# A change to a kernel

A Trainium2 kernel in raw Bass. Each change is traced through the code before it is run; then its result is given, and at the end why.

## The inputs

The reference program's inputs, by name, type and shape:

~~~text
L0_attn_x: float32 [8, 512, 512]
L0_attn_w_attn: float32 [512, 1536]
L0_attn_b_attn: float32 [1536]
L0_attn_w_proj: float32 [512, 512]
L0_attn_b_proj: float32 [512]
L0_ffn_w_fc: float32 [2048, 512]
L0_ffn_w_proj: float32 [512, 2048]
~~~

## The kernel

This version passes the check below. Parts that the changes do not touch are left out, as marked.

~~~python
import numpy as np
from contextlib import ExitStack
import concourse.bass as bass
from concourse import mybir
BATCHES, T, E, HEADS = 8, 512, 512, 16
HD = E // HEADS
F = 4 * E
PARTS = 128
TB = T // PARTS
EC = E // PARTS
FC = F // PARTS
VW = 2 * HD + 1
# ... lines 13 to 16 left out
P_LIFT = 12 * float(np.log(2.0))
BIAS_UP = 16.0
ATTN_SCALE = float(E) ** -0.5
PROJ_K = ATTN_SCALE / S_UP
P_UP = 1.0 / (PROJ_K * BIAS_UP)
# ... lines 22 to 32 stand in the diff
MAGNITUDE_AT = {4: 3, 7: 0, 8: 1, 11: 2}
PIECE_ORDER = tuple(MAGNITUDE_AT.values())
PAIR_AT = {0: 4, 2: 5, 5: 6, 7: 7}
PAIR2_AT = {h: PAIRS + h - 4 for h in range(4, 4 + PAIRS)}
STEP_MAX = {8: 0, 9: 1, 10: 2, 11: 3, 12: 4, 13: 5}
# ... lines 38 to 43 left out
def general_plan(prev, here, nxt, setup):
    uses = []
    for u in range(FC):
        uses += [("shift", 0)] if here and u == SHIFT_AT else []
        uses += [("up", u)] if prev else []
# ... lines 49 to 51 left out
    for h in range(HEADS):
# ... lines 53 to 60 left out
N_FIRST = len(general_plan(False, False, True, False))
N_SETUP = len(general_plan(False, True, True, True))
# ... lines 63 to 65 left out
def score_plan(here, nxt):
    uses = [("max", h) for h in range(EARLY, HEADS)] + [("scores", 0)] if here else []
    for h in range(HEADS):
        if here and h + 1 < HEADS:
# ... lines 70 to 73 left out
def score_base(j):
    return 0 if isinstance(j, int) and j < 0 else 3 * EARLY + 3 * (2 * HEADS - len(STEP_MAX)) * j
# ... lines 76 to 81 left out
def general_bank(j, k):
    at = general_base(j) if isinstance(j, int) else N_FIRST + N_SETUP
    return (at + k) % 3
assert len(FIRST_MAX) + PAIRS_BEFORE == EARLY
def need(eng, semaphore, count):
    if not isinstance(count, int) or count > 0:
        eng.wait_ge(semaphore, count)
def build(nc, x, w_attn, b_attn, b_v, w_proj, b_proj, w_fc, w_down, rope, out):
# ... lines 90 to 93 left out
    HI, LO = 0, 1
    x_v = x.rearrange("(r p) e -> p r e", p=PARTS)
    out_v = out.rearrange("(r p) e -> r p e", p=PARTS)
    with ExitStack() as ctx:
        def sb(name, shape, dt):
            return ctx.enter_context(nc.sbuf_tensor(name, shape, dt))
        def sem(name):
            return ctx.enter_context(nc.semaphore(name))
# ... lines 102 to 104 left out
        t2T = sb("t2T", [PARTS, FC, E], f16)
        c_sum = sb("c_sum", [PARTS, E], f32)
# ... lines 107 to 110 left out
        ones32 = sb("ones32", [PARTS, PARTS], f32)
# ... lines 112 to 115 left out
        mask_rows = sb("mask_rows", [PARTS, T], f32)
        mhalf = sb("mhalf", [PARTS, TB], f32)
        qk = sb("qk", [PARTS, 2, HEADS, T], f16)
        v_sb = sb("v_sb", [PARTS, TB, HEADS, VW], f16)
        qkn = sb("qkn", [PARTS, 2, 4, T], f16)
        hT = sb("hT", [PARTS, 2, FC, T], f16)
        xT = sb("xT", [PARTS, 2, EC, T], f16)
        x2T = sb("x2T", [PARTS, 2, EC, T], f16)
        xo = sb("xo", [PARTS, TB, E], f32)
        xn = sb("xn", [PARTS, 2, E], f32)
        x1 = sb("x1", [PARTS, TB, E], f32)
# ... lines 127 to 132 stand in the diff
        m_f = sb("m_f", [HEADS * TB, PARTS], f32)
        m_half = sb("m_half", [HEADS * TB, 2, PARTS], f16)
        bn = sb("bn", [PARTS, 4, TB, 6], f32)
        mv = sb("mv", [PARTS, 4, TB, 2], f32)
        veps = sb("veps", [PARTS, 4, TB], f32)
# ... lines 138 to 140 left out
        h_negm = sb("h_negm", [PARTS, TB], f32)
# ... lines 142 to 153 left out
        len_piece = FC * E // PIECES
        stage = hT[:, :, :, :].rearrange("p a c t -> p (a c t)").bitcast(f32)
# ... lines 156 to 158 left out
        oT = hT[:, 1, 8:12, :].rearrange("p c t -> p (c t)").rearrange(
# ... lines 160 to 169 left out
        m_stage = acc[:, 0:PARTS]
        t16 = acc_add[:, :].bitcast(f16).rearrange("p (r e) -> p r e", r=2)
        below = acc[:, :].bitcast(f16).rearrange("p (r e) -> p r e", r=2)
        unused_out = x2T[:, 0, :, :].rearrange("p c t -> p (c t)")
        score = [ctx.enter_context(nc.psum_tensor(f"score{i}", [PARTS, 512], f32)) for i in range(3)]
        gen = [ctx.enter_context(nc.psum_tensor(f"gen{i}", [PARTS, 512], f32)) for i in range(3)]
# ... lines 176 to 182 stand in the diff
        wqk_in = [sem(f"wqk_in{c}") for c in range(EC)]
        wfc_in, wdown_in = ([sem(f"{n}{i}") for i in range(PIECES)] for n in ("wfc_in", "wdown_in"))
        stacked = [sem(f"stacked{g}") for g in range(4)]
        shift_rows = sem("shift_rows")
        stored = [sem(f"stored{i}") for i in range(2)]
        consts, rows_zero, ident_copy, k_rows = (
            sem(n) for n in ("consts", "rows_zero", "ident_copy", "k_rows"))
        wv_hi, wp_hi, rot_cross, rot_step, rot_done, wqk_hi = (
            sem(n) for n in ("wv_hi", "wp_hi", "rot_cross", "rot_step", "rot_done", "wqk_hi"))
        w_low, w_ready, bias_step, bias_cols = (sem(n) for n in ("w_low", "w_ready", "bias_step", "bias_cols"))
        v_proj, p_step = sem("v_proj"), sem("p_step")
        dve_half = sem("dve_half")
        g_sums, g_step, g_total, tern_half, tern_ready, sign_full, sign_drained = (
            sem(n) for n in ("g_sums", "g_step", "g_total", "tern_half", "tern_ready", "sign_full", "sign_drained"))
        c_full, c_ready = sem("c_full"), sem("c_ready")
        g_full, g_drained = sem("g_full"), sem("g_drained")
        s_full, s_drained = sem("s_full"), sem("s_drained")
        pv_full, pv_drained = sem("pv_full"), sem("pv_drained")
        down_full, down_drained = sem("down_full"), sem("down_drained")
        hsum_full, hsq_full = sem("hsum_full"), sem("hsq_full")
        xn_ready, xT_hi, v_hi, qk_hi, h_full, exp_full = (
            sem(n) for n in ("xn_ready", "xT_hi", "v_hi", "qk_hi", "h_full", "exp_full"))
        gelu_done = sem("gelu_done")
        oT_hi, y_full, y_ready, xn2_ready, x2T_hi, fin_ready = (
            sem(n) for n in ("oT_hi", "y_full", "y_ready", "xn2_ready", "x2T_hi", "fin_ready"))
        m_neg, m_hi, o_sums, o_recip, o_ready, x1_ready = (
            sem(n) for n in ("m_neg", "m_hi", "o_sums", "o_recip", "o_ready", "x1_ready"))
        bn_done = [sem(f"bn_done{i}") for i in range(4)]
        mv_done = [sem(f"mv_done{i}") for i in range(4)]
        ln_terms = [sem(f"ln_terms{i}") for i in range(4)]
        h_step, h_terms = sem("h_step"), sem("h_terms")
# ... lines 214 to 219 stand in the diff
                return PARTS * s
            return 512 + (PARTS * (tb - 1) if s == 0 else 384 if s == 2 else 512 + PARTS * (tb - 2))
        SCORE_W = (512, 512, 256)
        usual = (True, True, True, False)
        first = [(-1, False, False, True, False), (0, False, True, True, True), (1, *usual)]
# ... lines 225 to 234 left out
        def _(sp):
# ... lines 236 to 247 left out
            for i in PIECE_ORDER:
                if i < PIECES - 1:
                    sp.wait_ge(w_low, 1 + i + 2)
                per = FC // PIECES
# ... lines 252 to 255 left out
            sp.dma_start(qk[96:98, 1, :, :], t16[96:98, 0, :].unsqueeze(1).to_broadcast([2, HEADS, T])
                         ).then_inc(k_rows, 16)
            def iteration(j, prev, here, nxt, setup):
                G, g0 = general_plan(prev, here, nxt, setup), general_base(j)
                S, s0 = score_plan(here, nxt), score_base(j)
                if nxt and here:
                    row = TB * (j + 1) if isinstance(j, int) else sp.snap(TB * (j + 1))
                    need(sp, xn_ready, TB * (j + 1))
# ... lines 264 to 266 left out
                def load_down(i):
                    sp.wait_ge(tern_ready, FC // PIECES * (i + 1))
# ... lines 269 to 273 left out
                if here:
                    sp.wait_ge(g_drained, g0 + G["shift", 0] + 1)
                    for half in (HI, LO):
# ... lines 277 to 280 left out
                def store(tb):
                    row = TB * (j - 1) + tb if isinstance(j, int) else sp.snap(TB * (j - 1) + tb)
                    sp.wait_ge(out_ready, TB * (j - 1) + tb + 1)
                    sp.dma_start(out_v[bass.ds(row, 1), :, :].rearrange("r p e -> p (r e)"), xn[:, tb % 2, :]
                                 ).then_inc(stored[tb % 2], 16)
# ... lines 286 to 297 left out
                for g in range(4):
                    if g == 3 and here:
                        if prev:
                            sp.wait_ge(down_full, TB * j)
                        if setup:
                            sp.wait_ge(tern_ready, 2 * FC)
                        row = TB * j if isinstance(j, int) else sp.snap(TB * j)
                        sp.dma_start(xres, x_v[:, bass.ds(row, TB), :]).then_inc(xres_in, 16)
# ... lines 306 to 312 stand in the diff
                sp.wait_ge(half, 16 * 2 * BATCHES)
        @block.tensor
        def _(pe):
            pe.wait_ge(consts, CONSTS)
            pe.wait_ge(ident_copy, 3)
            def bias_columns():
                pe.wait_ge(bias_step, 2)
                for i in range(2 * EC):
                    mm = nc.tensor.matmul(down[:, i:i + 1], b_r1[:, PARTS * i:PARTS * (i + 1)], ones32[0:1, 0:1],
                                          start=True, stop=True)
                mm.then_inc(bias_cols, 1)
            def value_bias_projected():
# ... lines 325 to 327 left out
                for c in range(EC):
                    mm = nc.tensor.matmul(down[0:33, :], vb_cols[:, c, :], x1[:, c, :], start=(c == 0),
                                          stop=(c == EC - 1))
                mm.then_inc(v_proj, 1)
            def gamma_total(m):
# ... lines 333 to 335 left out
                nc.tensor.matmul(down[:, m:m + 1], ones32[:, :], gt[:, m:m + 1], start=True, stop=True
                                 ).then_inc(g_total, 1)
            def sign_turn(pair):
# ... lines 339 to 341 left out
                for k in range(2):
                    for c in range(EC):
                        at = E * k + PARTS * c
                        mm = nc.tensor.transpose(signs[:, at:at + PARTS], t16[:, k, PARTS * c:PARTS * (c + 1)],
                                                 ident16[:, :])
                mm.then_inc(sign_full, 1)
            def iteration(j, prev, here, nxt, setup):
                G, g0 = general_plan(prev, here, nxt, setup), general_base(j)
                S, s0 = score_plan(here, nxt), score_base(j)
                def claim(name, n):
                    k = G[name, n]
                    need(pe, g_drained, g0 + k - 2)
                    return gen[general_bank(j, k)]
                def drained(name, n):
                    pe.wait_ge(g_drained, g0 + G[name, n] + 1)
                def claim_score(use, i):
                    need(pe, s_drained, s0 + S[use] + i - 2)
                    return score[i]
                def turn(bank, block):
                    for c in range(EC):
                        mm = nc.tensor.transpose(bank[:, PARTS * c:PARTS * (c + 1)], block(c), ident32[:, :])
                    return mm
                def products(bank, pairs, start=True, stop=True):
                    for n, (a, b) in enumerate(pairs):
                        mm = nc.tensor.matmul(bank[:, :], a, b, start=(start and n == 0),
                                              stop=(stop and n == len(pairs) - 1))
                    return mm
                def up(u):
                    bank = claim("up", u)
                    cols = slice(PARTS * u, PARTS * (u + 1))
                    products(bank, [(t1T[:, c, cols], x2T[:, HI, c, :]) for c in range(EC)], stop=False)
                    if u == 0:
                        pe.wait_ge(g_drained, g0)
                    products(bank, [(t1T[:, c, cols], x2T[:, LO, c, :]) for c in range(EC)], start=False
                             ).then_inc(g_full, 1)
                def hidden_sums(u):
                    drained("up", u)
                    for half in (HI, LO):
                        for tb in range(TB):
                            first, final = u == 0 and half == HI, u == FC - 1 and half == LO
                            mm = nc.tensor.matmul(pv[:, H_SUM + tb:H_SUM + tb + 1],
                                                  hT[:, half, u, PARTS * tb:PARTS * (tb + 1)], ones16[:, 0:1],
                                                  start=first and tb == 0, stop=final, skip_group_check=True)
                    if u == FC - 1:
# ... lines 386 to 400 stand in the diff
                                                  start=(u == 0 and half == HI), stop=(u == FC - 1 and half == LO))
                    if part == 3:
                        mm.then_inc(down_full, 1)
                def max_pass(u, ahead=0, in_general=False):
                    if u % 4 == 0:
                        pe.wait_ge(stacked[u // 4], 192 * (j + ahead + 1))
                    for i, tbs in enumerate(((3,), (0, 2), (1,))):
# ... lines 408 to 411 left out
                        at = 0
                        for tb in tbs:
                            n = PARTS * (tb + 1)
                            mm = nc.tensor.matmul(bank[:, at:at + n], qk[0:96, 0, u, PARTS * tb:PARTS * (tb + 1)],
                                                  qk[0:96, 1, u, 0:n], start=(at == 0), stop=True,
                                                  skip_group_check=True)
                            at += n
                        mm.then_inc(g_full if in_general else s_full, 1)
                def scores(h):
                    def part(bank, at, s, t0, t1, start):
                        return nc.tensor.matmul(bank[:, at:at + t1 - t0], qk[0:98, 1, h, PARTS * s:PARTS * (s + 1)],
# ... lines 423 to 430 left out
                    for s in range(TB):
                        mm = part(bank, PARTS * s, s, PARTS * s, PARTS * (s + 1), False)
                    mm.then_inc(s_full, 1)
                    bank = claim_score(("scores", h), 1)
                    part(bank, 0, 0, PARTS, T, True)
                    part(bank, 384, 2, 3 * PARTS, T, False).then_inc(s_full, 1)
                    bank = claim_score(("scores", h), 2)
                    part(bank, 0, 1, 2 * PARTS, T, True).then_inc(s_full, 1)
                def weigh(h):
                    pe.wait_ge(s_drained, s0 + S["scores", h] + 3)
                    need(pe, pv_drained, HEADS * j + h)
                    if prev and here and h == SQUARES_AT:
                        square_sums()
                    for tb in range(TB):
                        for s in range(tb + 1):
                            for half in (HI, LO):
                                at = block_at(s, tb)
                                mm = nc.tensor.matmul(pv[:, VW * tb:VW * (tb + 1)],
                                                      probs[:, h % 2, half, at:at + PARTS], v_sb[:, s, h, :],
                                                      start=(s == 0 and half == HI), stop=(s == tb and half == LO))
                    mm.then_inc(pv_full, 1)
                def x_turn(tb):
                    pe.wait_ge(xn_ready, TB * (j + 1) + tb + 1)
                    bank = claim("xT", tb)
                    turn(bank, lambda c: xn[:, tb % 2, PARTS * c:PARTS * (c + 1)]).then_inc(g_full, 1)
                def values(tb):
                    if not here and tb == 0:
                        drained("xT", 3)
# ... lines 459 to 461 left out
                    products(bank, [(xT[:, a, c, rows], wa[:, b, c, cols]) for c in range(EC)
                                    for a, b in ((HI, HI), (HI, LO), (LO, HI))]
                             ).then_inc(g_full, 1)
                def queries_keys(g, which):
                    if (g, which) == (0, 0) and here:
                        drained("xT", 3)
                    bank = claim("qk", (g, which))
                    cols = slice(E * which + PARTS * g, E * which + PARTS * (g + 1))
                    products(bank, [(wa[:, a, c, cols], xT[:, b, c, :]) for c in range(EC)
                                    for a, b in ((HI, HI), (HI, LO), (LO, HI))]).then_inc(g_full, 1)
                def o_turn(tb):
                    if tb == 0:
                        pe.wait_ge(o_ready, HEADS * (j + 1))
                    bank = claim("oT", tb)
                    turn(bank, lambda c: xo[:, tb, PARTS * c:PARTS * (c + 1)]).then_inc(g_full, 1)
                def project(tb):
                    if setup and tb == 0:
                        pe.wait_ge(w_ready, 3)
                    if tb < 3:
                        pe.wait_ge(s_drained, s0 + S["scores", HEADS - 1] + tb + 1)
                    else:
                        pe.wait_ge(pv_drained, HEADS * (j + 1))
# ... lines 484 to 486 left out
                    products(bank, [(oT[:, tb % 2, HI, c, :], wp[:, b, c, :]) for c in range(EC) for b in (HI, LO)],
                             start=False, stop=False)
                    drained("oT", tb)
                    products(bank, [(oT[:, tb % 2, LO, c, :], wp[:, HI, c, :]) for c in range(EC)], start=False
                             ).then_inc(y_full, 1)
                def x2_turn(tb):
                    pe.wait_ge(xn2_ready, TB * j + tb + 1)
                    bank = claim("x2T", tb)
                    turn(bank, lambda c: xn[:, tb % 2, PARTS * c:PARTS * (c + 1)]).then_inc(g_full, 1)
                for u in range(FC):
                    if here and u == SHIFT_AT:
                        pe.wait_ge(s_drained, s0 + S["max", HEADS - 1] + 3)
                        bank = claim("shift", 0)
                        nc.tensor.transpose(bank[:, 0:PARTS], mx[:, :], ident32[:, :]).then_inc(g_full, 1)
                    if here and u == 0:
                        max_pass(MAX_AT[0])
                    if prev:
# ... lines 504 to 510 stand in the diff
                    if setup and u in PAIR_AT:
                        sign_turn(PAIR_AT[u])
                    if nxt and u in X_AT:
                        x_turn(X_AT[u])
# ... lines 515 to 522 stand in the diff
                    ffn_down(0, 2)
                    ffn_down(0, 3)
                    if not here:
                        square_sums()
                if nxt and not here:
# ... lines 528 to 531 left out
                for h in range(HEADS):
# ... lines 533 to 542 left out
                    pieces = DOWN_AT.get(h, ()) if prev else ()
                    if h:
                        for tb, part in pieces:
                            ffn_down(tb, part)
                    if here:
                        if h + 1 < HEADS:
# ... lines 549 to 564 left out
                if here:
# ... lines 566 to 573 left out
                    if setup:
                        pe.wait_ge(sign_drained, 2 * PAIRS)
                        for u in range(FC):
                            mm = nc.tensor.matmul(down[:, :], ones16[:, :], t2T[:, u, :], start=(u == 0),
                                                  stop=(u == FC - 1))
                        mm.then_inc(c_full, 1)
# ... lines 580 to 591 left out
        def _(act):
# ... lines 593 to 596 left out
            def iteration(j, prev, here, nxt, setup):
                G, g0 = general_plan(prev, here, nxt, setup), general_base(j)
# ... lines 599 to 605 left out
                def hidden(u):
                    bank = filled("up", u)
                    nc.scalar.activation(hT[:, HI, u, :], bank[:, :], ACT.Gelu, scale=gam[:, 0:1])
                    whole = nc.scalar.activation(bank[:, :], bank[:, :], ACT.Gelu, scale=gam[:, 0:1])
                    if not here:
                        whole.then_inc(gelu_done, 1)
                        if u >= 3:
                            act.wait_ge(sq_step, SQ_STEPS * (j - 1) + u - 2)
                        act.wait_ge(gelu_done, u + 1)
                        whole = nc.scalar.activation(xn[:, u % 2, :] if u else acc[:, :], bank[:, :], ACT.Square)
                    whole.then_inc(h_full, 1)
                def normalise(tb):
                    nc.scalar.activation(xn[:, tb % 2, :], xo[:, tb, :], ACT.Identity, bias=shift[:, LX, tb:tb + 1],
                                         scale=rstd[:, LX, tb:tb + 1]).then_inc(xn_ready, 1)
                def x_turned(tb):
                    high(xT[:, HI, :, PARTS * tb:PARTS * (tb + 1)], blocks(filled("xT", tb))).then_inc(xT_hi, 1)
                def values(tb):
                    bank = filled("v", tb)
                    if here and tb == 0:
                        act.wait_ge(pv_full, HEADS * (j + 1))
                    high(v_sb[:, tb, :, 0:HD], blocks(bank, HD)).then_inc(v_hi, 1)
                def queries_keys(g, which):
# ... lines 628 to 630 left out
                    if which == 0:
                        need(act, stacked[(g - 2) % 4], 192 * (j + 1 + (1 if g >= 2 else 0)))
                    high(qkn[:, g % 2, 1 + which, :], bank[:, :], bias=qk_bias[:, EC * which + g:EC * which + g + 1]
                         ).then_inc(qk_hi, 1)
                def exponents(h):
                    for i, n in enumerate(SCORE_W):
                        act.wait_ge(s_full, s0 + S["scores", h] + i + 1)
                        nc.scalar.activation(probs[:, h % 2, HI, 512 * i:512 * i + n], score[i][:, 0:n], ACT.Exp,
# ... lines 639 to 641 left out
                def final(tb):
                    act.wait_ge(ln_ready[LF], TB * (j - 1) + tb + 1)
                    nc.scalar.activation(xn[:, tb % 2, :], xn[:, tb % 2, :], ACT.Identity, bias=shift[:, LF, tb:tb + 1],
                                         scale=rstd[:, LF, tb:tb + 1]).then_inc(fin_ready, 1)
                def o_turned(tb):
                    high(oT[:, tb % 2, HI, :, :], blocks(filled("oT", tb))).then_inc(oT_hi, 1)
                def normalise_y(tb):
                    act.wait_ge(ln_ready[LP], TB * j + tb + 1)
                    need(act, x1_ready, TB * j + tb - 1)
# ... lines 651 to 653 left out
                def normalise2(tb):
                    if tb < 2 and prev:
                        act.wait_ge(stored[tb], 16 * 2 * j)
# ... lines 657 to 659 left out
                def x2_turned(tb):
                    high(x2T[:, HI, :, PARTS * tb:PARTS * (tb + 1)], blocks(filled("x2T", tb))).then_inc(x2T_hi, 1)
# ... lines 662 to 669 left out
                def sign_turned(pair):
                    act.wait_ge(sign_full, pair + 1)
                    if pair < PAIRS:
                        at = 2 * PARTS * pair
# ... lines 674 to 704 left out
                if nxt and not here:
                    for c in range(EC):
                        act.wait_ge(rot_done, c + 1)
                        high(wa[:, HI, c, 0:2 * E], rot1[:, c % 2, :], scale=W_UP).then_inc(wqk_hi, 1)
                        values(c)
                for h in range(HEADS):
                    if nxt and h in QK_AT:
                        queries_keys(*QK_AT[h])
                    if nxt and not here:
                        if h == 3:
                            act.wait_ge(wp_in, 16)
                            high(wp[:, HI, :, :], x1[:, :, :], scale=W_UP).then_inc(wp_hi, 1)
# ... lines 717 to 760 left out
        def _(dve):
# ... lines 762 to 768 left out
            def rotation(c):
# ... lines 770 to 773 left out
                V.tensor_tensor(rot1[:, c % 2, :].rearrange("p (a e) -> p a e", a=2),
                                wa_in[:, c, 0:2 * E].rearrange("p (a e) -> p a e", a=2), cos2, ALU.mult
                                ).then_inc(rot_step, 1)
            def rotated_low(c):
                dve.wait_ge(wqk_hi, c + 1)
                V.scalar_tensor_tensor(out=wa[:, LO, c, 0:2 * E], in0=rot1[:, c % 2, :], scalar=W_UP,
                                       in1=wa[:, HI, c, 0:2 * E], op0=ALU.mult, op1=ALU.subtract).then_inc(w_low, 1)
            def value_weights():
                dve.wait_ge(wv_hi, 1)
                for c in range(EC):
                    last_op = V.scalar_tensor_tensor(out=wa[:, LO, c, 2 * E:3 * E], in0=wa_in[:, c, 2 * E:3 * E],
                                                     scalar=W_UP, in1=wa[:, HI, c, 2 * E:3 * E],
                                                     op0=ALU.mult, op1=ALU.subtract)
# ... lines 787 to 791 left out
                V.tensor_tensor(b_r1.rearrange("p (a e) -> p a e", a=2), b_row.rearrange("p (a e) -> p a e", a=2),
                                c_row, ALU.mult).then_inc(bias_step, 1)
            def biases():
                dve.wait_ge(bias_step, 1)
                dve.wait_ge(rot_cross, 2 * EC + 2)
                V.tensor_tensor(b_r1, b_r1, b_r2, ALU.add).then_inc(bias_step, 1)
            def bias_ready():
                dve.wait_ge(bias_cols, 1)
                V.tensor_scalar(qk_bias[:, :], down[:, 0:2 * EC], W_UP, None, ALU.mult).then_inc(w_ready, 1)
            def projection_weights():
                dve.wait_ge(wp_hi, 1)
                for c in range(EC):
                    last_op = V.scalar_tensor_tensor(out=wp[:, LO, c, :], in0=x1[:, c, :], scalar=W_UP,
                                                     in1=wp[:, HI, c, :], op0=ALU.mult, op1=ALU.subtract)
                last_op.then_inc(w_ready, 1)
            def projection_bias():
                dve.wait_ge(v_proj, 1)
                V.scalar_tensor_tensor(out=pb_in[0:33, :], in0=down[0:33, :], scalar=ATTN_SCALE, in1=pb_in[0:33, :],
                                       op0=ALU.mult, op1=ALU.add).then_inc(p_step, 1)
                dve.wait_ge(p_step, 2)
                V.tensor_scalar(p_bias[:, :], pb_in, P_UP, None, ALU.mult).then_inc(p_step, 1)
                dve.wait_ge(p_step, 3)
                V.scalar_tensor_tensor(out=p_bias[32:33, :], in0=pb_in[32:33, :], scalar=P_UP,
                                       in1=p_bias[32:33, :], op0=ALU.mult, op1=ALU.subtract).then_inc(w_ready, 1)
            def iteration(j, prev, here, nxt, setup):
                G, g0 = general_plan(prev, here, nxt, setup), general_base(j)
# ... lines 818 to 822 left out
                def magnitude(m):
                    dve.wait_ge(g_sums, PIECES * (m + 1))
                    V.tensor_reduce(gt[:, m:m + 1], gs[:, PIECES * m:PIECES * (m + 1)], AX.X, ALU.add
                                    ).then_inc(g_step, 1)
                def thresholds(m):
                    s0 = 1 + 5 * m
                    dve.wait_ge(g_total, m + 1)
                    V.tensor_scalar(gam[:, m:m + 1], down[:, m:m + 1], 1.0 / (F * E), None, ALU.mult
                                    ).then_inc(g_step, 1)
                    dve.wait_ge(g_step, s0 + 1)
                    V.tensor_scalar(theta[:, m, 0:1], gam[:, m:m + 1], EPS_BIT, 0.5, ALU.add, ALU.mult
                                    ).then_inc(g_step, 1)
                    V.tensor_scalar(theta[:, m, 1:2], gam[:, m:m + 1], EPS_BIT, -0.5, ALU.add, ALU.mult
                                    ).then_inc(g_step, 1)
                    V.tensor_tensor(g_sq[:, m:m + 1], gam[:, m:m + 1], gam[:, m:m + 1], ALU.mult).then_inc(g_step, 1)
                    dve.wait_ge(g_step, s0 + 4)
                    if m == 1:
                        V.reciprocal(g_sq[:, 0:1], g_sq[:, 1:2]).then_inc(g_step, 1)
                        dve.wait_ge(g_step, s0 + 5)
                        V.tensor_scalar(c_fin[:, :], g_sq[:, 0:1], EPS_LN, None, ALU.mult).then_inc(g_step, 1)
                        dve.wait_ge(g_step, s0 + 6)
                def ternary(pair):
                    for k in range(2):
                        m, u = divmod(2 * pair + k, FC)
# ... lines 847 to 859 left out
                def hidden_low(u):
                    dve.wait_ge(h_full, FC * (j - 1) + u + 1)
                    low(hT[:, LO, u, :], bank_of("up", u)[:, :], hT[:, HI, u, :]).then_inc(g_drained, 1)
                def maxima(u, ahead=0, in_general=False):
# ... lines 864 to 868 left out
                    for i, tbs in enumerate(((3,), (0, 2), (1,))):
                        bank = bank_of("next max", 3 * u + i) if in_general else score[i]
                        at = 0
                        for tb in tbs:
                            n = PARTS * (tb + 1)
                            part = bank[:, at:at + n]
                            op = V.tensor_tensor_reduce(part, part, mask_rows[:, T - n:T], 1.0, -3.0e38, ALU.add,
                                                        ALU.max, mx[:, TB * u + tb:TB * u + tb + 1])
                            at += n
                        op.then_inc(g_drained if in_general else s_drained, 1)
                def halve_maxima():
                    bank = bank_of("shift", 0)
                    dve.wait_ge(g_full, g0 + G["shift", 0] + 1)
                    V.tensor_scalar(m_f[:, :], bank[0:HEADS * TB, 0:PARTS], -1.0 / ROW_UP, P_LIFT * S_UP / ROW_UP,
                                    ALU.mult, ALU.add).then_inc(m_neg, 1)
                    dve.wait_ge(m_neg, j + 1)
                    V.tensor_copy(m_half[:, HI, :], m_f[:, :]).then_inc(m_hi, 1)
                    dve.wait_ge(m_hi, j + 1)
                    low(m_half[:, LO, :], m_f[:, :], m_half[:, HI, :]).then_inc(g_drained, 1)
                def moments(ln, tb):
                    V.tensor_scalar(negm[:, ln, tb:tb + 1], bn[:, ln, tb, 1:2], bn[:, ln, tb, 4:5], -0.5,
                                    ALU.add, ALU.mult)
# ... lines 891 to 893 left out
                def x_moments(tb):
                    if tb == 0:
                        dve.wait_ge(x_in, 16 * (j + 2))
                    V.bn_stats(bn[:, LX, tb, :], xo[:, tb, :]).then_inc(bn_done[LX], 1)
                    dve.wait_ge(bn_done[LX], TB * (j + 1) + tb + 1)
                    moments(LX, tb)
                    if tb == TB - 1:
# ... lines 901 to 916 stand in the diff
                                           in1=h_msq[:, :], op0=ALU.mult, op1=ALU.subtract).then_inc(h_step, 1)
                    dve.wait_ge(h_step, 3 * (j - 1) + 3)
                    V.tensor_scalar(e_fin[:, :], h_var[:, :], EPS_BIT, c_fin[:, 0:1], ALU.add, ALU.mult
                                    ).then_inc(h_terms, 1)
                def final(tb):
                    n = TB * (j - 1) + tb
                    dve.wait_ge(down_full, n + 1)
# ... lines 924 to 932 stand in the diff
                def final_terms(tb):
                    n = TB * (j - 1) + tb
                    if tb == 0:
                        dve.wait_ge(h_terms, j)
                    dve.wait_ge(mv_done[LF], n + 1)
                    V.tensor_tensor(veps[:, LF, tb:tb + 1], mv[:, LF, tb, 1:2], e_fin[:, tb:tb + 1], ALU.add
                                    ).then_inc(ln_terms[LF], 1)
                def x_low(tb):
                    dve.wait_ge(xT_hi, TB * (j + 1) + tb + 1)
                    cols = slice(PARTS * tb, PARTS * (tb + 1))
                    low(xT[:, LO, :, cols], blocks(bank_of("xT", tb)), xT[:, HI, :, cols]).then_inc(g_drained, 1)
# ... lines 944 to 947 left out
                def qk_low(g, which):
                    dve.wait_ge(qk_hi, 8 * (j + 1) + 2 * g + which + 1)
                    V.scalar_tensor_tensor(out=qkn[:, g % 2, 3 * which, :], in0=bank_of("qk", (g, which))[:, :],
                                           scalar=qk_bias[:, EC * which + g:EC * which + g + 1],
                                           in1=qkn[:, g % 2, 1 + which, :], op0=ALU.add, op1=ALU.subtract
                                           ).then_inc(g_drained, 1)
                def probs_low(h):
                    for i, n in enumerate(SCORE_W):
                        dve.wait_ge(exp_full, 48 * j + 3 * h + i + 1)
                        at = 512 * i
                        low(probs[:, h % 2, LO, at:at + n], score[i][:, 0:n], probs[:, h % 2, HI, at:at + n]
                            ).then_inc(s_drained, 1)
                def head_output(h):
                    n = HEADS * j + h
                    dve.wait_ge(pv_full, n + 1)
                    res = pv[:, 0:VW * TB].rearrange("p (b w) -> p b w", b=TB)
                    V.reciprocal(r_sum[:, h % 2, :], res[:, :, HD]).then_inc(o_recip, 1)
                    pairs = bass.AP(pv, 0, [[512, PARTS], [VW, TB], [1, HD], [HD + 1, 2]])
                    V.tensor_reduce(oA[:, h % 2, :, :], pairs, AX.X, ALU.add).then_inc(pv_drained, 1)
# ... lines 967 to 970 left out
                    V.tensor_tensor(xo[:, :, HD * h:HD * (h + 1)], oA[:, h % 2, :, :],
                                    r_sum[:, h % 2, :].unsqueeze(2).to_broadcast([PARTS, TB, HD]), ALU.mult
                                    ).then_inc(o_ready, 1)
                def o_low(tb):
                    dve.wait_ge(oT_hi, TB * j + tb + 1)
                    low(oT[:, tb % 2, LO, :, :], blocks(bank_of("oT", tb)), oT[:, tb % 2, HI, :, :]
                        ).then_inc(g_drained, 1)
                def y_moments(tb):
# ... lines 979 to 984 left out
                    terms(LP, slice(tb, tb + 1), EPS_LN / PROJ_K ** 2, None, ALU.add)
                def first_sum(tb):
# ... lines 987 to 990 left out
                    V.tensor_tensor(x1[:, tb, :], y_sb[:, tb % 2, :], xres[:, tb, :], ALU.add).then_inc(x1_ready, 1)
# ... lines 992 to 996 left out
                    terms(L1, slice(tb, tb + 1), 1.0 + EPS_BIT, EPS_LN * EPS_BIT, ALU.mult, ALU.add)
                def x2_low(tb):
                    dve.wait_ge(x2T_hi, TB * j + tb + 1)
                    cols = slice(PARTS * tb, PARTS * (tb + 1))
                    low(x2T[:, LO, :, cols], blocks(bank_of("x2T", tb)), x2T[:, HI, :, cols]).then_inc(g_drained, 1)
                for u in range(FC):
# ... lines 1003 to 1008 left out
                    if prev:
                        hidden_low(u)
                    if nxt and u < TB:
                        x_moments(u)
                    if nxt and not here and u == X_NORM_AT:
                        rotation(0)
# ... lines 1015 to 1031 stand in the diff
                        dve.wait_ge(rot_step, c + 1)
                        dve.wait_ge(rot_cross, 2 * c + 2)
                        V.tensor_tensor(rot1[:, c % 2, :], rot1[:, c % 2, :], rot2[:, c % 2, :], ALU.add
                                        ).then_inc(rot_done, 1)
                        if c >= 1:
# ... lines 1037 to 1044 left out
                for h in range(HEADS):
# ... lines 1046 to 1051 left out
                    if nxt and not here and h in FIRST_MAX:
                        maxima(FIRST_MAX[h], 1)
                    if nxt and not here and h == 3:
                        projection_weights()
                    if nxt and not here and h == 6:
# ... lines 1057 to 1071 stand in the diff
                    if setup and h == 2:
                        thresholds(1)
                    if setup and h + 1 in PAIR2_AT:
                        ternary(PAIR2_AT[h + 1])
                if nxt and not here:
# ... lines 1077 to 1081 left out
                if prev and not here:
                    final(3)
                    final_moments(3)
                    final_terms(3)
                if here:
# ... lines 1087 to 1090 left out
                    if prev:
                        final(3)
                        final_moments(3)
                        final_terms(3)
# ... lines 1095 to 1114 left out
                if setup:
                    dve.wait_ge(c_full, 1)
                    V.tensor_copy(c_sum[:, :], down[:, :]).then_inc(c_ready, 1)
            run(dve, iteration)
        @block.gpsimd
        def _(pool):
            P = nc.gpsimd
# ... lines 1122 to 1125 left out
            const(P.memset(ident32[:, :], 0.0))
            const(P.memset(mask_rows[:, :], 0.0))
            const(P.memset(m_stage, 0.0))
            const(P.memset(ones16[:, :], 1.0))
            const(P.memset(ones32[:, :], 1.0))
            const(P.memset(lift[:, :], BIAS_UP))
            const(P.memset(mhalf[:, :], -0.5))
            const(P.memset(mx[:, :], 0.0))
            const(P.memset(t16[:, 0, :], ROW_UP))
            const(P.memset(v_sb[:, :, :, HD:HD + 1], 1.0))
            P.memset(row_stage, 0.0).then_inc(rows_zero, 1)
            pool.wait_ge(consts, 3)
            const(P.affine_select(out=ident32[:, :], in_=ident32[:, :], compare_op=ALU.not_equal, fill=1.0, base=0,
                                  pattern=[[-1, PARTS]], channel_multiplier=1))
            const(P.affine_select(out=mask_rows[:, 3 * PARTS:T], in_=mask_rows[:, 3 * PARTS:T], compare_op=ALU.is_ge,
                                  fill=NEG, base=0, pattern=[[-1, PARTS]], channel_multiplier=1))
            const(P.affine_select(out=m_stage, in_=m_stage, compare_op=ALU.is_ge, fill=NEG, base=0,
                                  pattern=[[1, PARTS]], channel_multiplier=-1))
            assert n_const[0] == CONSTS
            def crossed(out, w, n):
# ... lines 1146 to 1148 left out
                for k in range(2):
                    sin = s2[:, :, k].unsqueeze(1).to_broadcast([n, 2, E // 2])
                    P.tensor_tensor(o2[:, :, :, k], w2[:, :, :, 1 - k], sin, ALU.mult).then_inc(rot_cross, 1)
# ... lines 1152 to 1160 left out
            def iteration(j, prev, here, nxt, setup):
                G, g0 = general_plan(prev, here, nxt, setup), general_base(j)
                S, s0 = score_plan(here, nxt), score_base(j)
                def power(ln, tbs, terms_n, n):
                    pool.wait_ge(ln_terms[ln], terms_n)
                    width = tbs.stop - tbs.start
                    P.tensor_tensor(rstd[:, ln, tbs], veps[:, ln, tbs], mhalf[:, 0:width], ALU.pow
                                    ).then_inc(ln_pow[ln], 1)
                    pool.wait_ge(ln_pow[ln], n)
                    P.tensor_tensor(shift[:, ln, tbs], negm[:, ln, tbs], rstd[:, ln, tbs], ALU.mult
# ... lines 1171 to 1174 left out
                def squares(u):
                    if not here:
                        if u:
                            pool.wait_ge(h_full, FC * (j - 1) + u + 1)
                            if u >= 2:
                                pool.wait_ge(sq_step, SQ_STEPS * (j - 1) + u - 1)
# ... lines 1181 to 1196 stand in the diff
                        pool.wait_ge(g_step, 5 * m + 4)
                    if n >= 2:
                        pool.wait_ge(tern_ready, n - 1)
                    P.tensor_scalar(below[:, n % 2, :], stage[:, E * u:E * (u + 1)], theta[:, m, 1:2], None,
                                    ALU.is_lt).then_inc(tern_half, 1)
                def finish(tb):
                    n = TB * (j - 1) + tb
                    pool.wait_ge(fin_ready, n + 1)
                    P.tensor_tensor(xn[:, tb % 2, :], xn[:, tb % 2, :], x1[:, tb, :], ALU.add).then_inc(out_ready, 1)
                for u in range(FC):
                    if prev:
# ... lines 1208 to 1216 left out
                if setup:
                    for n in range(FC, 2 * FC):
                        under(n)
                if prev:
# ... lines 1221 to 1233 left out
def rope_table():
    freqs = (np.float32(THETA) ** (-(np.arange(0, HD, 2, dtype=np.float32) / np.float32(HD)))).astype(np.float32)
    angle = np.outer(np.arange(HEADS, dtype=np.float32), freqs).astype(np.float32)
# ... lines 1237 to 1239 left out
def kernel(L0_attn_x, L0_attn_w_attn, L0_attn_b_attn, L0_attn_w_proj, L0_attn_b_proj, L0_ffn_w_fc, L0_ffn_w_proj):
    import concourse.bacc as bacc
    from concourse.bass_utils import run_bass_kernel_spmd
    arrays = {
        "x": np.ascontiguousarray(L0_attn_x).reshape(BATCHES * T, E),
        "w_attn": np.ascontiguousarray(L0_attn_w_attn),
        "b_attn": np.ascontiguousarray(L0_attn_b_attn).reshape(1, 3 * E),
        "b_v": np.ascontiguousarray(np.asarray(L0_attn_b_attn)[2 * E:].reshape(EC, PARTS).T),
# ... lines 1248 to 1255 left out
    out = nc.dram_tensor("out", (BATCHES * T, E), mybir.dt.float32, kind="ExternalOutput").ap()
    build(nc, *args, out)
    result = run_bass_kernel_spmd(nc, [arrays], core_ids=[0])
    return result.results[0]["out"].reshape(BATCHES, T, E)
~~~

## The check

Each version is built for the chip and then run in the instruction-level simulator with its race detector on. The run must end, and the outputs must be finite and agree with the reference within bounds. A version can fail by a data race, a semaphore race, a deadlock, NaN or inf, wrong values, a read of memory that it has not written, or a refusal by the build. The simulator fills memory that was never written with NaN and refuses most reads of bytes that still belong to an earlier tile.

## Change 1, to the kernel above

~~~diff
--- before.py
+++ after.py
@@ -22,11 +22,11 @@
 EPS_LN, EPS_BIT = 1e-5, 1e-6
 NEG = -1.0e30
 QK_AT = {1: (0, 0), 2: (0, 1), 3: (1, 0), 4: (1, 1), 7: (2, 0), 8: (2, 1), 11: (3, 0), 12: (3, 1)}
-DOWN_AT = {0: [(1, 0)], 5: [(1, 1), (1, 2)], 6: [(1, 3)], 9: [(2, 0), (2, 1)], 10: [(2, 2), (2, 3)],
-           13: [(3, 0), (3, 1)], 14: [(3, 2), (3, 3)]}
-FINAL_AT = {8: 1, 12: 2}
-SQUARES_AT = 6
-FINISH_AT = {6: 0, 9: 1, 13: 2}
+DOWN_AT = {0: [(1, 0)], 5: [(1, 1), (1, 2)], 6: [(1, 3)], 11: [(2, 0), (2, 1)], 12: [(2, 2), (2, 3)],
+           14: [(3, 0), (3, 1)], 15: [(3, 2), (3, 3)]}
+FINAL_AT = {13: 2}
+SQUARES_AT = 9
+FINISH_AT = {10: 0, 11: 1, 14: 2}
 FIRST_MAX = {8: 0, 11: 1}
 PAIRS = FC // 2
 PAIRS_BEFORE = PAIRS // 2
@@ -127,6 +127,7 @@
         probs = sb("probs", [PARTS, 2, 2, 1280], f16)
         acc = sb("acc", [PARTS, T], f32)
         acc_add = sb("acc_add", [PARTS, T], f32)
+        acc_sum = sb("acc_sum", [PARTS, T], f32)
         oA = sb("oA", [PARTS, 2, TB, HD], f32)
         r_sum = sb("r_sum", [PARTS, 2, TB], f32)
         mx = sb("mx", [PARTS, PARTS], f32)
@@ -176,7 +177,7 @@
         pv = ctx.enter_context(nc.psum_tensor("pv", [PARTS, 512], f32))
         down = ctx.enter_context(nc.psum_tensor("down", [PARTS, 512], f32))
         y_banks = (*score, pv)
-        SQ_STEPS = 3 * FC
+        SQ_STEPS = 4 * FC
         H_SUM, H_SQ = 264, 268
         x_in, xres_in = sem("x_in"), sem("xres_in")
         wv_in, wp_in, rope_in, rows_in = sem("wv_in"), sem("wp_in"), sem("rope_in"), sem("rows_in")
@@ -214,6 +215,7 @@
         ln_pow = [sem(f"ln_pow{i}") for i in range(4)]
         ln_ready = [sem(f"ln_ready{i}") for i in range(4)]
         sq_step, out_ready = sem("sq_step"), sem("out_ready")
+        centred = sem("centred")
         signs = down[:, :].bitcast(f16)
         def block_at(s, tb):
             if s == tb:
@@ -306,7 +308,7 @@
                     if nxt:
                         stack(g)
                     if prev:
-                        for tb in ((), (0, 1), (2,), (3,))[g]:
+                        for tb in ((), (0,), (1, 2), (3,))[g]:
                             store(tb)
             run(sp, iteration)
             for half in stored:
@@ -386,15 +388,18 @@
                         mm.then_inc(hsum_full, 1)
                 def square_sums():
                     pe.wait_ge(sq_step, SQ_STEPS * j if here else SQ_STEPS * (j - 1) + FC - 1)
-                    for tb in range(TB):
-                        mm = nc.tensor.matmul(pv[:, H_SQ + tb:H_SQ + tb + 1], acc[:, PARTS * tb:PARTS * (tb + 1)],
-                                              ones32[:, 0:1], start=True, stop=True)
+                    for at, of in ((H_SUM, acc_sum), (H_SQ, acc))[0 if here else 1:]:
+                        for tb in range(TB):
+                            mm = nc.tensor.matmul(pv[:, at + tb:at + tb + 1], of[:, PARTS * tb:PARTS * (tb + 1)],
+                                                  ones32[:, 0:1], start=True, stop=True)
                     mm.then_inc(hsq_full, 1)
                 def ffn_down(tb, part):
                     if isinstance(j, int) and j == 1 and (tb, part) == (0, 0):
                         pe.wait_ge(c_ready, 1)
                     if part == 0:
                         need(pe, down_drained, TB * (j - 1) + tb)
+                    if tb == 0 and here:
+                        drained("up", 4 * part + 3)
                     for u in range(4 * part, 4 * part + 4):
                         for half in (HI, LO):
                             mm = nc.tensor.matmul(down[:, :], hT[:, half, u, PARTS * tb:PARTS * (tb + 1)], t2T[:, u, :],
@@ -504,7 +509,7 @@
                         if u == 0:
                             pe.wait_ge(x2T_hi, TB * j)
                         up(u)
-                        if u >= 2:
+                        if u >= 2 and not here:
                             hidden_sums(u - 2)
                     if here and u and u in MAX_AT:
                         max_pass(MAX_AT[u])
@@ -515,8 +520,9 @@
                 if prev:
                     ffn_down(0, 0)
                     ffn_down(0, 1)
-                    hidden_sums(FC - 2)
-                    hidden_sums(FC - 1)
+                    if not here:
+                        hidden_sums(FC - 2)
+                        hidden_sums(FC - 1)
                 if here:
                     scores(0)
                 if prev:
@@ -901,16 +907,15 @@
                         dve.wait_ge(mv_done[LX], TB * (j + 2))
                         terms(LX, slice(0, TB), EPS_LN, None, ALU.add)
                 def hidden_mean():
-                    dve.wait_ge(hsum_full, j)
-                    if not here:
-                        dve.wait_ge(hsq_full, j)
+                    if here:
+                        dve.wait_ge(pv_full, HEADS * j + SQUARES_AT + 1)
+                    else:
+                        dve.wait_ge(hsum_full, 1)
+                    dve.wait_ge(hsq_full, j)
                     V.tensor_scalar(h_negm[:, :], pv[:, H_SUM:H_SUM + TB], -1.0 / F, None, ALU.mult
                                     ).then_inc(h_step, 1)
                     dve.wait_ge(h_step, 3 * (j - 1) + 1)
                 def hidden_variance():
-                    if here:
-                        dve.wait_ge(pv_full, HEADS * j + SQUARES_AT + 1)
-                    dve.wait_ge(hsq_full, j)
                     V.tensor_tensor(h_msq[:, :], h_negm[:, :], h_negm[:, :], ALU.mult).then_inc(h_step, 1)
                     dve.wait_ge(h_step, 3 * (j - 1) + 2)
                     V.scalar_tensor_tensor(out=h_var[:, :], in0=pv[:, H_SQ:H_SQ + TB], scalar=1.0 / F,
@@ -924,9 +929,20 @@
                     need(dve, stored[tb % 2], 16 * (2 * (j - 1) + tb // 2))
                     V.scalar_tensor_tensor(out=xn[:, tb % 2, :], in0=c_sum[:, :], scalar=h_negm[:, tb:tb + 1],
                                            in1=down[:, :], op0=ALU.mult, op1=ALU.add).then_inc(down_drained, 1)
+                def drain(tb):
+                    need(dve, stored[tb % 2], 16 * (2 * (j - 1) + tb // 2))
+                    dve.wait_ge(down_full, TB * (j - 1) + tb + 1)
+                    V.tensor_copy(xn[:, tb % 2, :], down[:, :]).then_inc(down_drained, 1)
+                def centre(tb):
+                    dve.wait_ge(down_drained, TB * (j - 1) + tb + 1)
+                    V.scalar_tensor_tensor(out=xn[:, tb % 2, :], in0=c_sum[:, :], scalar=h_negm[:, tb:tb + 1],
+                                           in1=xn[:, tb % 2, :], op0=ALU.mult, op1=ALU.add).then_inc(centred, 1)
                 def final_moments(tb):
                     n = TB * (j - 1) + tb
-                    dve.wait_ge(down_drained, n + 1)
+                    if here and tb == 0:
+                        dve.wait_ge(centred, j)
+                    else:
+                        dve.wait_ge(down_drained, n + 1)
                     V.bn_stats(bn[:, LF, tb, :], xn[:, tb % 2, :]).then_inc(bn_done[LF], 1)
                     dve.wait_ge(bn_done[LF], n + 1)
                     moments(LF, tb)
@@ -1015,17 +1031,20 @@
                         rotation(1)
                     if nxt and u in X_AT:
                         x_low(X_AT[u])
-                if prev:
+                if prev and not here:
                     hidden_mean()
-                    if not here:
-                        hidden_variance()
+                    hidden_variance()
                 if here:
                     probs_low(0)
-                if prev:
+                if prev and here:
+                    drain(0)
+                if prev and not here:
                     final(0)
                     final_moments(0)
-                    if not here:
-                        final_terms(0)
+                    final_terms(0)
+                    final(1)
+                    final_moments(1)
+                    final_terms(1)
                 if nxt and not here:
                     value_weights()
                     for c in range(EC):
@@ -1057,15 +1076,22 @@
                         projection_bias()
                     if prev and h in FINAL_AT:
                         final(FINAL_AT[h])
-                    if prev and here and h == SQUARES_AT:
-                        hidden_variance()
-                        final_terms(0)
                     if here:
                         if nxt and h in STEP_MAX:
                             maxima(STEP_MAX[h], 1, in_general=True)
                         if h + 1 < HEADS:
                             probs_low(h + 1)
+                        if prev and h == SQUARES_AT:
+                            hidden_mean()
+                            hidden_variance()
                         head_output(h)
+                    if prev and here and h == SQUARES_AT:
+                        final(1)
+                        centre(0)
+                        final_moments(0)
+                        final_terms(0)
+                        final_moments(1)
+                        final_terms(1)
                     if prev and h in FINAL_AT:
                         final_moments(FINAL_AT[h])
                         final_terms(FINAL_AT[h])
@@ -1181,16 +1207,20 @@
                             P.tensor_tensor(acc[:, :], acc[:, :], xn[:, u % 2, :], ALU.add).then_inc(sq_step, 1)
                         return
                     pool.wait_ge(g_drained, g0 + G["up", u] + 1)
-                    n = SQ_STEPS * (j - 1) + 3 * u
+                    n = SQ_STEPS * (j - 1) + 4 * u
                     if u:
                         pool.wait_ge(sq_step, n)
-                    whole = acc_add if u else acc
-                    P.tensor_tensor(whole[:, :], hT[:, HI, u, :], hT[:, LO, u, :], ALU.add).then_inc(sq_step, 1)
-                    pool.wait_ge(sq_step, n + 1)
-                    P.tensor_tensor(whole[:, :], whole[:, :], whole[:, :], ALU.mult).then_inc(sq_step, 1 if u else 2)
-                    if u:
+                        P.tensor_tensor(acc_add[:, :], hT[:, HI, u, :], hT[:, LO, u, :], ALU.add).then_inc(sq_step, 1)
+                        pool.wait_ge(sq_step, n + 1)
+                        P.tensor_tensor(acc_sum[:, :], acc_sum[:, :], acc_add[:, :], ALU.add).then_inc(sq_step, 1)
                         pool.wait_ge(sq_step, n + 2)
+                        P.tensor_tensor(acc_add[:, :], acc_add[:, :], acc_add[:, :], ALU.mult).then_inc(sq_step, 1)
+                        pool.wait_ge(sq_step, n + 3)
                         P.tensor_tensor(acc[:, :], acc[:, :], acc_add[:, :], ALU.add).then_inc(sq_step, 1)
+                    else:
+                        P.tensor_tensor(acc_sum[:, :], hT[:, HI, u, :], hT[:, LO, u, :], ALU.add).then_inc(sq_step, 1)
+                        pool.wait_ge(sq_step, n + 1)
+                        P.tensor_tensor(acc[:, :], acc_sum[:, :], acc_sum[:, :], ALU.mult).then_inc(sq_step, 3)
                 def under(n):
                     m, u = divmod(n, FC)
                     if u == 0:
~~~

### Trace

1. Inventory of the hunks, in order.
 - Constants: DOWN_AT moves tb 2 to h=11, 12 and tb 3 to h=14, 15. FINAL_AT keeps only tb 2, at 13. SQUARES_AT is 9, FINISH_AT is 10, 11, 14.
 - New SBUF `acc_sum`, 2 KiB per partition. SQ_STEPS becomes 64. New semaphore `centred`.
 - SP: store order becomes (), (0), (1,2), (3).
 - PE: `square_sums` also fills pv[H_SUM..] from `acc_sum`. `ffn_down` gains a drained wait. `hidden_sums` runs only when not here.
 - DVE: `hidden_mean` moves to h=9 when here. New `drain` and `centre`. `final_moments(0)` waits on `centred`. The last iteration takes tb 1 early.
 - Pool: `squares` also keeps `acc_sum`, in four steps.

2. Pool counts. With n = 64(j-1)+4u, u=0 increments 1 and then 3, reaching n+4. For u=1 it waits n, then each of four operations increments by one behind waits n+1, n+2, n+3, reaching n+4. At u=15 the end is 64(j-1)+64 = 64j, which is PE's `SQ_STEPS * j`. In the last iteration (j=8) the base is 64*7, and the seven iterations j=1..7 supplied exactly that.

3. Is `acc_sum` read before it is written? Its first write is at u=0, and the add at u=1 waits n=4 first. In the last iteration the slice `[0 if here else 1:]` drops the `acc_sum` entry, so nothing reads it there.

4. Could Pool overwrite `acc_sum` or `acc` in j+1 while PE still reads j's? Pool u=0 waits `g_drained` past "up" 0 of j+1. DVE drains that bank after PE filled it, and PE issues `up(0)` after the older `square_sums`. The Trainium skill on TensorE states that matmuls start and complete in program order. Ordered.

5. pv. The heads use columns 0..259 and the sums 264..271. `square_sums` in weigh(9) follows `need(pe, pv_drained, HEADS * j + h)`, so head 8 has been read out. Each sum is a single matmul with start=True. The skill's PSUM page says this clears has_written bits over the bank, not data. No accumulation is open there, and the following `weigh` groups start afresh. DVE reads the sums after `pv_full >= 16j+10` and `hsq_full >= j`. PE next writes pv after `pv_drained` 16j+10, which comes in `head_output(9)`, issued after both hidden functions. No overlap in the bank.

6. Waits lost with `hidden_sums`. Its `drained("up", u)` had put every hT block ahead of `ffn_down`. Now `if tb == 0 and here: drained("up", 4 * part + 3)` waits for blocks 3, 7, 11, 15; later tb follow on PE. `hidden_low` waits `h_full`, so HI from ACT is covered as well as LO. When not here, `hidden_sums` reaches u=13 in the loop and 15 before parts 2 and 3. `hsum_full` now rises only once, and the wait is `hsum_full, 1`: consistent.

7. Did the old `hidden_sums` also guard pv after `project(3)`? The first pv write is now weigh(0), behind `s_drained` for scores 0. That needs this iteration's exponents on ACT and `probs_low(0)` on DVE, both queued after any reads of y from the previous iteration. The skill calls both queues strict FIFO. Closed by that wait.

8. down bank, j=1. drain(0) waits `down_full >= 1`, copies to xn[0] and makes `down_drained` 1. `ffn_down(1,0)` needs 1, and (1,3) at h=6 makes `down_full` 2. DVE's final(1) at h=9 makes `down_drained` 2, ahead of PE's (2,0) at h=11. (2,3) at h=12 makes `down_full` 3; final(2) at DVE h=13 makes 3, ahead of (3,0) at h=14. (3,3) at h=15 makes 4, and final(3) comes after the loop. Acyclic.

9. `centre(0)` waits `down_drained >= 1` when final(1) has already issued. Can the wrong increment satisfy it? final(1) depends on `down_full` 2, whose matmuls waited for the drain's increment. So the drain comes first in any case. `centred` rises once for each j=1..7, matching `centred, j`. final_moments(1) waits for 2, which is final(1) itself.

10. h_negm. Does final(1) or `centre` read it too early? `hidden_mean` ends by waiting h_step 3(j-1)+1 and runs earlier in h=9; the variance steps reach +3. `final_terms` waits `h_terms` j. All three steps are supplied. The waits taken out of `hidden_variance` now stand in `hidden_mean`, just before it in both branches.

11. xn reuse. xn[0] is held from drain(0) to store(0). x_low, in the earlier u loop, shows that x transposes have finished with it. drain waits `stored[0]` at 32(j-1), final(2) waits 32(j-1)+16, final(3) the same on half 1, matching stores 0,2 and 1,3. In the last iteration xn holds squares, but `hsq_full` precedes final(0) and final(1).

12. SP deadlock? After stack(1), store(0) waits for finish(0), which needs DVE h=9. Meanwhile stack(2) is held back. The h=8..13 early maxima use heads 0..5, hence stacked[0] and stacked[1] only; ACT's g=2 and g=3 need those same two. weigh(9) needs no stack(2). store(1) and store(2) follow stack(2), and final(3) needs store(1). xres then waits `down_full` 4j from h=15, which needs only store(0) through final(2). No ring is visible.

13. ACT and Pool placement of final and finish stands in left-out lines. A one-step gap separates terms at DVE h=9 and 13 from finish at 10 and 14, as it did for 8 and 9 earlier. Terms at h=9 need exponents up to 10 and no ACT final of this batch.

14. oT overlays hT[:,1,8:12]. Pool's hT reads end before weigh(9), and the ffn reads end at h=15; o_turn comes after these on PE, and ACT writes oT from its result. Ordered.

15. Legality. The copy and scalar_tensor_tensor have at most one PSUM input; Pool touches only SBUF; the PE operands are f32 in SBUF and f32 PSUM columns. `acc_sum` grows SBUF by 2 KiB; the total cannot be formed, since allocations are left out, and it remains the residual risk.

16. Weighing. No printed line gives a fault. The riskiest new access is `centre(0)` rewriting xn[0] after the late mean, closed by the `down_drained` wait, the h_step wait and `centred`. The forecast is a pass.

Verdict before the run: it passes the check (chance of passing: 84 in 100).

### Result

The version passed the check. It also gave the right result on a Trainium2 chip.

## Why change 1 passed

A near version failed with a data race:

~~~text
RaceCondition: Single-core race (core 0)
READ(hT) without proper synchronization with prior op WRITE(hT) which is Activation instruction #218, but this READ is only synchronized with Activation instructions through #217.
Prior Instruction I-11153 : ACT Activation wait:S[g_full]>=78 out=[dt.float16@hT_set+7168:[[16384, 128], [1, 512]]] in=[dt.float32@gen2_set:[[512, 128], [1, 512]], 0, dt.float32@gam_set:[[2, 128], [1, 1]], 0] func=ActivationFunctionType.Gelu 
[cut]
~~~

From that version to this one:

~~~diff
--- before.py
+++ after.py
@@ -399,4 +399,6 @@
                     if part == 0:
                         need(pe, down_drained, TB * (j - 1) + tb)
+                    if tb == 0 and here:
+                        drained("up", 4 * part + 3)
                     for u in range(4 * part, 4 * part + 4):
                         for half in (HI, LO):
@@ -906,5 +908,7 @@
                         terms(LX, slice(0, TB), EPS_LN, None, ALU.add)
                 def hidden_mean():
-                    if not here:
+                    if here:
+                        dve.wait_ge(pv_full, HEADS * j + SQUARES_AT + 1)
+                    else:
                         dve.wait_ge(hsum_full, 1)
                     dve.wait_ge(hsq_full, j)
@@ -1078,9 +1082,10 @@
                         if h + 1 < HEADS:
                             probs_low(h + 1)
+                        if prev and h == SQUARES_AT:
+                            hidden_mean()
+                            hidden_variance()
                         head_output(h)
                     if prev and here and h == SQUARES_AT:
-                        hidden_mean()
                         final(1)
-                        hidden_variance()
                         centre(0)
                         final_moments(0)
~~~

The change most easily breaks where `hidden_sums` stops running while another batch follows. Its `drained("up", u)` had been the tensor engine's proof that each hT block was complete. In the kernel before the change, the calls for `FC - 2` and `FC - 1` ran ahead of `ffn_down(0, 2)` and `ffn_down(0, 3)`.

The near version lacked `if tb == 0 and here: drained("up", 4 * part + 3)`. Its message names a Gelu write by ACT at hT offset 7168, ordered only through instruction #217 where #218 was needed. The pattern's other sizes count elements, so 7168/512 gives block 14; the message does not print the reader. It is likely `ffn_down(0, 3)`, which reads blocks 12 to 15. Earlier blocks are mostly covered already, because each `claim` waits for `g0 + k - 2` drains before a bank is reused. The last blocks have no such later claim ahead of the read.

With the added line, part 3 waits for the drain of block 15. That increment is made by `hidden_low(15)`, which follows `hidden_low(14)` on the vector queue and itself waits `h_full` for ACT's write. Both halves are then ordered before the read. This rule comes from the message and the code.

The trace in hindsight. The forecast was right. Step 6 decided it: it named the lost `drained("up", u)`, the new wait on blocks 3, 7, 11 and 15, and the `h_full` link that covers ACT's half. Steps 7 and 13 rest partly on left-out lines: the reads of y, and where `finish` and ACT's final step are issued. Step 15 left the SBUF total open. The pass shows that the build accepted the space, that no deadlock arose in step 12's chain, and that the checker found no race. The correct result on the chip is reported separately and rests on its own run.

To carry over. When a consumer that carried a semaphore wait is removed from a path, check that every later reader of the same buffer on that queue still waits for the last blocks, which later bank claims do not cover.
